# A change to a kernel

A Trainium2 kernel in Tile for eight cores. Each change is traced through the code before it is run; then its result is given, and at the end why.

## The inputs

From the reference program:

~~~python
kernel_name = 'mk_flamingo_gated_d1_seqx_r4_d4dccf'
~~~

The reference program's inputs, by name, type and shape, before any split over the cores:

~~~text
x: bfloat16 [4, 512, 512]
ctx_2048: bfloat16 [4, 1601, 512]
g_xattn: bfloat16 [1]
g_ffn: bfloat16 [1]
L0_ffn_w_gate: bfloat16 [512, 2048]
L0_ffn_w_up: bfloat16 [512, 2048]
L0_ffn_w_down: bfloat16 [2048, 512]
~~~

## The kernel

This version passes the check below.

~~~python
from contextlib import ExitStack
import numpy as np
import ml_dtypes
from concourse import bass, mybir
BF = mybir.dt.bfloat16
F32 = mybir.dt.float32
I32 = mybir.dt.int32
U16 = mybir.dt.uint16
ALU = mybir.AluOpType
ACT = mybir.ActivationFunctionType
ENG = mybir.EngineType
PSUM = bass.MemoryType.PSUM
DEN_LO, DEN_HI = 1e-15, 1e15
SCALE = 1.0 / float(np.sqrt(32.0))
NKC = 13
def input_shard_spec():
    return {
        "x": (("core_a", "core_b"), None, None),
        "ctx_2048": (("core_a", "core_b"), None, None),
    }
def mask_table():
    p = np.arange(128)[:, None]
    pos = np.arange(128)
    tabs = []
    for par in range(2):
        vis = lambda t: (p <= 2 * t[None, :] + par + 1).astype(np.float32)
        m = [np.tile(vis((pos + 32)[:32]), (1, 4)), np.tile(vis((pos - 32)[32:]), (1, 4)), np.tile(vis((pos - 96)[96:]), (1, 4))]
        tabs.append(np.concatenate(m, 1))
    return np.stack(tabs).astype(ml_dtypes.bfloat16)
def tail_mask_table():
    key = np.arange(512)[None, :]
    row = np.arange(128)[:, None]
    return np.stack([np.stack([(key <= 2 * (128 * b + row) + par).astype(np.float32) for b in range(2)])
                     for par in range(2)]).astype(ml_dtypes.bfloat16)
def kernel(tc, ins, outs):
    nc = tc.nc
    x, ctx = ins["x"], ins["ctx_2048"]
    wg, wu, wd = ins["L0_ffn_w_gate"], ins["L0_ffn_w_up"], ins["L0_ffn_w_down"]
    out = outs[0]
    pid = nc.partition_id()
    par = nc.snap(pid % 2)
    table = nc.inline_tensor(mask_table(), name="masks")
    tail_table = nc.inline_tensor(tail_mask_table(), name="tailmasks")
    eye = nc.inline_tensor(np.eye(128, dtype=np.float32).astype(ml_dtypes.bfloat16), name="eye")
    with ExitStack() as es:
        one = es.enter_context(tc.tile_pool(name="one", bufs=1))
        ppool = es.enter_context(tc.tile_pool(name="pp", bufs=4))
        work = es.enter_context(tc.tile_pool(name="work", bufs=2))
        ps3 = es.enter_context(tc.tile_pool(name="ps3", bufs=3, space=PSUM))
        ps1 = es.enter_context(tc.tile_pool(name="ps1", bufs=1, space=PSUM))
        es.enter_context(tc.manual_schedule(engines={ENG.PE, ENG.Activation, ENG.DVE, ENG.SP}))
        xin = one.tile([128, 2, 2, 512], BF, name="xin")
        xv = x.rearrange("o (b p two) d -> p (o b) two d", b=2, two=2)
        C = one.tile([128, NKC, 512], BF, name="C")
        cv = ctx.rearrange("o s d -> (o s) d")
        ident = one.tile([128, 128], BF, name="ident")
        def load_x(eng, b):
            eng.dma_start(out=xin[:, b], in_=xv[:, b])
        def load_c(eng, a, b):
            eng.dma_start(out=C[:, a:b, :], in_=cv[a * 128:b * 128, :].rearrange("(k p) d -> p k d", p=128))
        load_x(nc.sync, 0)
        nc.scalar.dma_start(out=ident[:], in_=eye[:])
        load_c(nc.sync, 0, 2)
        load_c(nc.sync, 2, 4)
        load_c(nc.scalar, 4, 6)
        cst = one.tile([128, 640], BF, name="cst")
        mh = one.tile([128, 1], F32, name="mh")
        nc.gpsimd.memset(mh[:], -0.5)
        zero = one.tile([128, 512], BF, name="zero")
        nc.vector.memset(zero[:], 0.0)
        ones = one.tile([128, 128], BF, name="ones")
        nc.gpsimd.memset(ones[:], 1.0)
        warm2 = one.tile([128, 2], F32, name="warm2")
        nc.scalar.activation(warm2[:], zero[:, 0:2], ACT.Tanh)
        load_c(nc.sync, 6, 8)
        load_c(nc.sync, 8, 10)
        load_c(nc.sync, 10, 12)
        nc.gpsimd.memset(C[64:128, 12, :], 0.0)
        nc.sync.dma_start(out=C[:65, 12, :], in_=cv[1536:1601, :])
        load_x(nc.sync, 1)
        nc.gpsimd.dma_start(out=cst[:], in_=table[:][bass.ds(par, 1)].rearrange("o p f -> (o p) f"))
        gx = one.tile([128, 2], BF, name="gx")
        nc.sync.dma_start(out=gx[:, 0:1], in_=ins["g_xattn"][:].partition_broadcast(128))
        nc.sync.dma_start(out=gx[:, 1:2], in_=ins["g_ffn"][:].partition_broadcast(128))
        Wg = one.tile([128, 4, 2048], BF, name="Wg")
        Wu = one.tile([128, 4, 2048], BF, name="Wu")
        Wd = one.tile([128, 4, 4, 512], BF, name="Wd")
        wgv = wg.rearrange("(k p) i -> p k i", p=128)
        wuv = wu.rearrange("(k p) i -> p k i", p=128)
        wdv = wd.rearrange("(s p c) d -> p s c d", p=128, c=4)
        for s in range(2):
            nc.sync.dma_start(out=Wg[:, 2 * s:2 * s + 2, :], in_=wgv[:, 2 * s:2 * s + 2, :])
            nc.sync.dma_start(out=Wu[:, 2 * s:2 * s + 2, :], in_=wuv[:, 2 * s:2 * s + 2, :])
        for s in range(2):
            nc.sync.dma_start(out=Wd[:, 2 * s:2 * s + 2], in_=wdv[:, 2 * s:2 * s + 2])
        V1 = one.tile([128, NKC, 16, 33], BF, name="V1")
        KT = one.tile([128, 4, NKC * 128], BF, name="KT")
        QT = one.tile([128, 4, 2, 128], BF, name="QT")
        nc.gpsimd.memset(V1[:, 0:12, :, 32:33], 1.0)
        nc.gpsimd.memset(V1[:, 12, :, 32:33], 0.0)
        nc.gpsimd.memset(V1[0:65, 12, :, 32:33], 1.0)
        PZ = [one.tile([128, 2, 4, 128], BF, name=f"PZ{i}") for i in range(2)]
        for z in PZ:
            nc.vector.memset(z[:], 0.0)
        tg = one.tile([128, 2], F32, name="tg")
        def v1_copy(k0, k1):
            nc.gpsimd.tensor_copy(V1[:, k0:k1, :, 0:32], C[:, k0:k1, :].rearrange("p k (h d) -> p k h d", d=32))
        def rsqrt(v, name):
            ve = work.tile([128, 1], F32, name=name + "e")
            nc.vector.tensor_scalar(out=ve[:], in0=v, scalar1=1e-5, scalar2=None, op0=ALU.add)
            r = work.tile([128, 1], F32, name=name + "r")
            rsqrt.last = nc.gpsimd.tensor_tensor(out=r[:], in0=ve[:], in1=mh[:], op=ALU.pow)
            return r
        def ln1(b):
            st = work.tile([128, 6], F32, name="st")
            mv = work.tile([128, 2], F32, name="mv")
            nc.vector.bn_stats(st[:], xin[:, b, bass.ds(par, 1), :].rearrange("p o d -> p (o d)"))
            nc.vector.bn_aggr(mv[:], st[:])
            r = rsqrt(mv[:, 1:2], f"ln1{b}")
            xn = work.tile([128, 512], BF, name="xn")
            nc.vector.tensor_scalar(out=xn[:], in0=xin[:, b, bass.ds(par, 1), :].rearrange("p o d -> p (o d)"), scalar1=mv[:, 0:1], scalar2=r[:, 0:1],
                                    op0=ALU.subtract, op1=ALU.mult)
            return xn
        def q_transposes(xn, pool, tag):
            tp = pool.tile([128, 4, 128], BF, name="tp", tag=tag)
            for k in range(4):
                nc.tensor.transpose(tp[:, k, :], xn[:, k * 128:(k + 1) * 128], ident[:])
            return tp
        def k_transposes(i):
            n = min(2, NKC - 2 * i)
            T = ps1.tile([128, 2, 4, 128], BF, name="T", tag="FAFAFAF"[i])
            for kk in range(n):
                for hc in range(4):
                    nc.tensor.transpose(T[:, kk, hc, :], C[:, 2 * i + kk, hc * 128:(hc + 1) * 128], ident[:])
            return T
        def k_evac(i, T, lo, hi, eng):
            n = min(2, NKC - 2 * i)
            src = T[:, 0:n, lo:hi].rearrange("p k c f -> p c k f")
            dst = KT[:, lo:hi, 2 * i * 128:(2 * i + n) * 128].rearrange("p c (k f) -> p c k f", k=n)
            if eng is nc.scalar:
                nc.scalar.copy(dst, src)
            else:
                eng.tensor_copy(dst, src)
        x1 = [one.tile([128, 512], F32, name=f"x1_{b}") for b in range(2)]
        st2 = [one.tile([128, 4, 6], F32, name=f"st2_{b}") for b in range(2)]
        rc = one.tile([128, 2, 16, 1], F32, name="rc")
        slots = [(b, hc, i) for b in range(2) for hc in range(4) for i in range(10 + 2 * b)]
        rounds = [slots[4 * r:4 * r + 4] for r in range(len(slots) // 4)]
        Ptile, AVtile, jobs = {}, {}, []
        def scores(r):
            S = [ps3.tile([128, 2, 4, 128], F32, name="S", tag="S") for _ in range(2)]
            P = Ptile[r] = ppool.tile([128, 4, 4, 128], BF, name="P")
            for s, (b, hc, k) in enumerate(rounds[r]):
                last = 8 + 2 * b
                parts = ((k, 0, 128, 0),) if k <= last else ((k, 32, 96, 0), (k + 1, 96, 32, 96))
                for kc, q0, n, o in parts:
                    for j in range(4):
                        p = slice(32 * j, 32 * j + 32)
                        nc.tensor.matmul(S[j // 2][:, j % 2, s, o:o + n], KT[p, hc, kc * 128:(kc + 1) * 128], QT[p, hc, b, q0:q0 + n],
                                         start=True, stop=True, skip_group_check=True)
            for i in range(2):
                nc.scalar.activation(P[:, 2 * i:2 * i + 2], S[i][:], ACT.Exp, scale=SCALE)
            for hb, hhc in sorted(set(x[:2] for x in rounds[r])):
                last = 8 + 2 * hb
                plain = [s for s, x in enumerate(rounds[r]) if x[:2] == (hb, hhc) and x[2] < last]
                masked = [s for s, x in enumerate(rounds[r]) if x[:2] == (hb, hhc) and x[2] >= last]
                if plain:
                    jobs.append((2 * r + 1, r, plain, (0, 1)))
                    jobs.append((2 * r + 2, r, plain, (2, 3)))
                if masked:
                    jobs.append((2 * r + 3, r, masked, (0, 1, 2, 3)))
        def masks(r):
            for s, (b, hc, k) in enumerate(rounds[r]):
                if k == 8 + 2 * b:
                    P, z = Ptile[r], PZ[hc % 2]
                    hq = lambda ap: ap.rearrange("p (h q) -> p h q", h=4)
                    pa = P[:, :, s, 0:32]
                    nc.vector.tensor_tensor(out=pa, in0=pa, in1=hq(cst[:, 0:128]), op=ALU.mult)
                    nc.vector.tensor_tensor(out=z[:, 0, :, 32:128], in0=P[:, :, s + 1, 0:96], in1=hq(cst[:, 128:512]), op=ALU.mult)
                    nc.vector.tensor_tensor(out=z[:, 1, :, 96:128], in0=P[:, :, s + 1, 96:128], in1=hq(cst[:, 512:640]), op=ALU.mult)
        def values(t, finish=False):
            closed = False
            while jobs and jobs[0][0] <= t and not (finish and len(jobs[0][3]) < 4):
                _, r, ss, heads = jobs.pop(0)
                b, hc, _ = rounds[r][ss[0]]
                last = 8 + 2 * b
                first = (b, hc) not in AVtile
                if first:
                    AVtile[b, hc] = ps1.tile([128, 4, 33], F32, name="AV", tag="AF"[hc % 2] if b == 0 else "A")
                AV, P, z = AVtile[b, hc], Ptile[r], PZ[hc % 2]
                for s in ss:
                    k = rounds[r][s][2]
                    for kc in (k,) if k <= last else (k, k + 1):
                        for j in heads:
                            lhs = P[:, j, s, :] if kc <= last else z[:, kc - last - 1, j, :]
                            nc.tensor.matmul(AV[:, j, :], lhs, V1[:, kc, hc * 4 + j, :], start=first, stop=(kc == last + 2),
                                             skip_group_check=True)
                            first = False
                if len(heads) == 4:
                    closed = True
                    r = rc[:, b, hc * 4:hc * 4 + 4]
                    nc.vector.reciprocal(r, AV[:, :, 32:33])
                    o1 = work.tile([128, 4, 32], F32, name="o1")
                    nc.vector.tensor_tensor(out=o1[:], in0=AV[:, :, 0:32], in1=r.to_broadcast([128, 4, 32]), op=ALU.mult)
                    sl = slice(hc * 128, (hc + 1) * 128)
                    nc.vector.scalar_tensor_tensor(out=x1[b][:, sl], in0=o1[:].rearrange("p h d -> p (h d)"), scalar=tg[:, 0:1],
                                                   in1=xin[:, b, bass.ds(par, 1), sl].rearrange("p o d -> p (o d)"), op0=ALU.mult, op1=ALU.add)
                    nc.vector.bn_stats(st2[b][:, hc, :], x1[b][:, sl])
            return closed
        def safe_head(b, h, tm, pen):
            hc, j = h // 4, h % 4
            p = slice(32 * j, 32 * j + 32)
            q = QT[p, hc, b, :]
            S = [ps3.tile([128, 2, 512], F32, name="Ssafe", tag="S") for _ in range(2)]
            for i in range(4):
                w = min(512, NKC * 128 - 512 * i)
                nc.tensor.matmul(S[i // 2][:, i % 2, 0:w], q, KT[p, hc, 512 * i:512 * i + w], start=True, stop=True)
            sc = one.tile([128, 1601], F32, name="sc")
            nc.vector.tensor_scalar(out=sc[:, 0:1024], in0=S[0][:].rearrange("p a b -> p (a b)"), scalar1=SCALE, scalar2=None, op0=ALU.mult)
            nc.vector.tensor_scalar(out=sc[:, 1024:1601], in0=S[1][:].rearrange("p a b -> p (a b)")[:, 0:577], scalar1=SCALE, scalar2=None, op0=ALU.mult)
            nc.vector.tensor_tensor(out=sc[:, 1089:1601], in0=sc[:, 1089:1601], in1=tm[:, b], op=ALU.mult)
            nc.vector.tensor_tensor(out=sc[:, 1089:1601], in0=sc[:, 1089:1601], in1=pen[:, b], op=ALU.add)
            mx = work.tile([128, 1], F32, name="mx")
            nc.vector.tensor_reduce(out=mx[:], in_=sc[:], axis=mybir.AxisListType.X, op=ALU.max)
            nm = work.tile([128, 1], F32, name="nm")
            nc.vector.tensor_scalar(out=nm[:], in0=mx[:], scalar1=-1.0, scalar2=None, op0=ALU.mult)
            P = ppool.tile([128, 4, 4, 128], BF, name="P")[:].rearrange("p a b c -> p (a b c)")[:, 0:NKC * 128]
            PT = ppool.tile([128, 4, 4, 128], BF, name="P")[:].rearrange("p a b c -> p (a b) c")
            nc.vector.memset(P[:, 1601:], 0.0)
            nc.scalar.activation(P[:, 0:1601], sc[:], ACT.Exp, bias=nm[:, 0:1])
            for lo, hi in ((0, 8), (8, NKC)):
                T = ps1.tile([128, 8, 128], BF, name="Tsafe", tag="F")
                for k in range(lo, hi):
                    nc.tensor.transpose(T[:, k - lo, :], P[:, k * 128:(k + 1) * 128], ident[:])
                nc.vector.tensor_copy(PT[:, lo:hi], T[:, 0:hi - lo])
            AV = ps1.tile([128, 33], F32, name="AVsafe", tag="A")
            for k in range(NKC):
                nc.tensor.matmul(AV[:], PT[:, k], V1[:, k, h, :], start=(k == 0), stop=(k == NKC - 1))
            r = rc[:, b, h]
            nc.vector.reciprocal(r, AV[:, 32:33])
            o1 = work.tile([128, 32], F32, name="o1s")
            nc.vector.tensor_scalar(out=o1[:], in0=AV[:, 0:32], scalar1=r, scalar2=None, op0=ALU.mult)
            sl = slice(h * 32, (h + 1) * 32)
            nc.vector.scalar_tensor_tensor(out=x1[b][:, sl], in0=o1[:], scalar=tg[:, 0:1],
                                           in1=xin[:, b, bass.ds(par, 1), sl].rearrange("p o d -> p (o d)"), op0=ALU.mult, op1=ALU.add)
            if j == 3:
                nc.vector.bn_stats(st2[b][:, hc, :], x1[b][:, hc * 128:(hc + 1) * 128])
        hT, hs, last_ops = {}, {}, []
        def ffn_stats(b):
            m2 = work.tile([128, 2], F32, name="m2")
            nc.vector.bn_aggr(m2[:], st2[b][:])
            return m2, rsqrt(m2[:, 1:2], "ln2")
        def ffn_in(b, m2, r2):
            h2 = work.tile([128, 512], BF, name="h2")
            nc.vector.tensor_scalar(out=h2[:], in0=x1[b][:], scalar1=m2[:, 0:1], scalar2=r2[:, 0:1],
                                    op0=ALU.subtract, op1=ALU.mult)
            return h2
        def ffn_transpose(b, h2):
            tp = ps1.tile([128, 4, 128], BF, name="tp2", tag="F")
            for k in range(4):
                nc.tensor.transpose(tp[:, k, :], h2[:, k * 128:(k + 1) * 128], ident[:])
            hT[b] = work.tile([128, 4, 128], BF, name="hT")
            nc.vector.tensor_copy(hT[b][:], tp[:])
            hs[b] = [one.tile([128, 4, 128], BF, name=f"hs{b}{s}") for s in range(4)]
        def sparsify(b, s, h, a):
            Q = work.tile([128, 4, 128], BF, name="Q", bufs=3)
            t1 = work.tile([128, 2, 128], BF, name="t1", bufs=3)
            th2 = work.tile([128, 1, 128], BF, name="th2", bufs=3)
            ge = work.tile([128, 4, 128], BF, name="ge", bufs=3)
            tt = nc.vector.tensor_tensor
            eng = nc.vector if s == 3 or (b, s) == (1, 2) else nc.gpsimd
            return [lambda: tt(out=Q[:, 0:4:3, :], in0=a[:, 0:2, :], in1=a[:, 2:4, :], op=ALU.max),
                    lambda: tt(out=Q[:, 1:3, :], in0=a[:, 0:2, :], in1=a[:, 2:4, :], op=ALU.min),
                    lambda: tt(out=t1[:], in0=Q[:, 0:2, :], in1=Q[:, 2:4, :], op=ALU.max),
                    lambda: tt(out=th2[:, 0, :], in0=t1[:, 0, :], in1=t1[:, 1, :], op=ALU.min),
                    lambda: tt(out=ge[:], in0=a[:], in1=th2[:].to_broadcast([128, 4, 128]), op=ALU.is_ge),
                    lambda: eng.tensor_tensor(out=hs[b][s][:], in0=ge[:], in1=h[:], op=ALU.mult)]
        def run(ops):
            for f in ops:
                f()
        def absolute(a, h):
            nc.vector.tensor_scalar(out=a[:].bitcast(U16), in0=h[:].bitcast(U16), scalar1=0x7FFF, scalar2=None, op0=ALU.bitwise_and)
        def gate_up(b, s, wide):
            if wide:
                G = ps3.tile([128, 2, 4, 128], F32, name="Gw", tag="S")[:, 0]
            else:
                G = ps1.tile([128, 4, 128], F32, name="G", tag="F")[:]
            U = ps3.tile([128, 2, 4, 128], F32, name="Uw", tag="S")[:, 0]
            h = work.tile([128, 4, 128], BF, name="h", bufs=3)
            a = work.tile([128, 4, 128], BF, name="a", bufs=3)
            via_act = b == 1 and s < 3
            a1 = work.tile([128, 4, 128], BF if via_act else F32, name="a1b" if via_act else "a1")
            u = work.tile([128, 4, 128], BF, name="u")
            def gate():
                nc.scalar.activation(a1[:], G, ACT.Silu)
            def prod():
                if via_act:
                    nc.scalar.copy(u[:], U)
                    nc.vector.tensor_tensor(out=h[:], in0=a1[:], in1=u[:], op=ALU.mult)
                else:
                    nc.vector.scalar_tensor_tensor(out=h[:], in0=a1[:], scalar=2.0 if b == 0 else 1.0, in1=U, op0=ALU.mult, op1=ALU.mult)
            def mag():
                if b == 0:
                    nc.scalar.activation(a[:], h[:], ACT.Abs)
                else:
                    absolute(a, h)
            def matmuls():
                for ps, W in ((G, Wg), (U, Wu)):
                    for c in range(4):
                        for k in range(4):
                            nc.tensor.matmul(ps[:, c, :], W[:, k, 512 * s + c:512 * s + 512:4], hT[b][:, k, :],
                                             start=(k == 0), stop=(k == 3), skip_group_check=True)
                        yield
            return matmuls(), gate, [prod, mag] + sparsify(b, s, h, a)
        def gate_up_narrow(s, post):
            gu = work.tile([128, 2, 4, 128], BF, name="gu")
            g2 = work.tile([128, 4, 128], BF, name="g2")
            th = work.tile([128, 4, 128], BF, name="th")
            h = work.tile([128, 4, 128], BF, name="h", bufs=3)
            a = work.tile([128, 4, 128], BF, name="a", bufs=3)
            ops = sparsify(0, s, h, a)
            def half(i, F):
                nc.vector.tensor_copy(gu[:, :, 2 * i:2 * i + 2, :], F[:])
                if i == 1:
                    nc.scalar.activation(th[:], gu[:, 0], ACT.Tanh, scale=0.5)
                    nc.gpsimd.tensor_tensor(out=g2[:], in0=gu[:, 0], in1=gu[:, 1], op=ALU.mult)
            def p2():
                nc.vector.scalar_tensor_tensor(out=h[:], in0=th[:], scalar=1.0, in1=g2[:], op0=ALU.add, op1=ALU.mult)
                absolute(a, h)
            def p3():
                for f in ops:
                    f()
            for i in range(2):
                F = ps1.tile([128, 2, 2, 128], F32, name="Fn", tag="F")
                for w, W in enumerate((Wg, Wu)):
                    for c in range(2):
                        for k in range(4):
                            nc.tensor.matmul(F[:, w, c, :], W[:, k, 512 * s + 2 * i + c:512 * s + 512:4], hT[0][:, k, :],
                                             start=(w == 0 and c == 0 and k == 0), stop=(k == 3), skip_group_check=True)
                        if w == 1 and c == 1:
                            post(1, lambda i=i, F=F: half(i, F))
                            if i == 1:
                                post(3, p2)
                                if s == 2:
                                    last_ops.extend(ops)
                                else:
                                    post(4, p3)
                        yield
        def down(b, Y, s, lo, hi):
            for c in range(4):
                nc.tensor.matmul(Y[:, lo:hi], hs[b][s][:, c, :], Wd[:, s, c, lo:hi], start=(s == 0 and c == 0), stop=(s == 3 and c == 3))
        def store(b, every, lo, hi):
            ov = out.rearrange("b (g p two) d -> g p b two d", g=2, two=2)[b]
            src = every.rearrange("p (b t) d -> p b t d", t=2)
            if hi - lo == 512:
                nc.sync.dma_start(out=ov.rearrange("p b t d -> p b (t d)"), in_=src.rearrange("p b t d -> p b (t d)"))
            else:
                for t, eng in enumerate((nc.sync, nc.scalar)):
                    eng.dma_start(out=ov[:, :, t, lo:hi], in_=src[:, :, t, :])
        wp = ps1.tile([128, 512], F32, name="wp", tag="A")
        for i in range(10):
            nc.tensor.matmul(wp[:], zero[:, 0:128], zero[:], start=True, stop=True)
        xn0 = ln1(0)
        ins0 = rsqrt.last.ins
        T = [k_transposes(0), k_transposes(1)]
        k_evac(0, T[0], 0, 1, nc.scalar)
        k_evac(0, T[0], 1, 4, nc.scalar)
        k_evac(1, T[1], 0, 1, nc.vector)
        tp = q_transposes(xn0, ps3, "S")
        nc.vector.tensor_copy(QT[:, 0:1, 0, :], tp[:, 0:1])
        k_evac(1, T[1], 1, 4, nc.scalar)
        scores(0)
        T2 = k_transposes(2)
        T3 = k_transposes(3)
        k_evac(2, T2, 0, 1, nc.vector)
        k_evac(3, T3, 0, 1, nc.vector)
        nc.vector.tensor_copy(QT[:, 1:4, 0, :], tp[:, 1:4])
        k_evac(2, T2, 1, 4, nc.vector)
        k_evac(3, T3, 1, 4, nc.vector)
        with tc.issue_after(ins0):
            for i in range(7):
                v1_copy(2 * i, min(2 * i + 2, NKC))
        n = 2 * len(rounds)
        filler = iter(())
        h2 = {}
        agenda = {}
        now = [0]
        resume = 0
        b1 = lambda t: t > 21
        def post(i, f):
            nonlocal resume
            fs = agenda.setdefault(now[0] + i, [])
            if i == 1:
                fs.insert(0, f)
                resume = now[0] + 2
            else:
                fs.append(f)
        for t in range(n):
            now[0] = t
            if t % 2 == 0 and t >= 2:
                masks(t // 2 - 1)
            for f in agenda.pop(t, []):
                f()
            if t % 2 and t // 2 + 1 < len(rounds):
                scores(t // 2 + 1)
            for i in {1: (4, 5), 4: (6,)}.get(t, ()):
                T[i % 2] = k_transposes(i)
                k_evac(i, T[i % 2], 0, 1, nc.vector)
            for i in {1: (5, 4), 4: (6,)}.get(t, ()):
                k_evac(i, T[i % 2], 1, 4, nc.vector)
            if t < 3:
                continue
            closed = values(t, finish=True)
            if t >= 26:
                for _ in range(2):
                    if t >= resume:
                        next(filler, None)
            if not (closed and b1(t)):
                values(t)
            if 22 <= t <= 23:
                keep = ps1.tile([128, 512], F32, name="keep", tag="F")
                nc.tensor.matmul(keep[:], zero[:, 0:128], zero[:], start=True, stop=True)
            if t == 3:
                nc.scalar.activation(tg[:], gx[:], ACT.Tanh)
                nc.vector.tensor_scalar(out=tg[:, 1:2], in0=tg[:, 1:2], scalar1=0.5, scalar2=None, op0=ALU.mult)
            if t == 7:
                xn1 = ln1(1)
            if t == 14:
                tp = q_transposes(xn1, ps1, "F")
                nc.vector.tensor_copy(QT[:, :, 1, :], tp[:])
            if t == 22:
                h2[0] = ffn_in(0, *ffn_stats(0))
            if t == 25:
                ffn_transpose(0, h2[0])
                def fill0():
                    for s in range(3):
                        yield from gate_up_narrow(s, post)
                filler = fill0()
        rest = [f for t in sorted(agenda) for f in agenda[t]]
        nc.scalar.activation(warm2[:], zero[:, 0:2], ACT.Silu)
        mm, gate, ops3 = gate_up(0, 3, True)
        for _ in range(6):
            next(mm)
        gate()
        masks(len(rounds) - 1)
        rest[0]()
        values(n + 2)
        m2, r2 = ffn_stats(1)
        ok = one.tile([128, 32], F32, name="ok")
        rcf = rc[:].rearrange("p b h o -> p (b h o)")
        nc.vector.tensor_scalar(out=ok[:], in0=rcf, scalar1=1.0 / DEN_HI, scalar2=None, op0=ALU.is_ge)
        ok2 = one.tile([128, 32], BF, name="ok2")
        nc.vector.scalar_tensor_tensor(out=ok2[:], in0=rcf, scalar=1.0 / DEN_LO, in1=ok[:], op0=ALU.is_le, op1=ALU.mult)
        run(last_ops[:2])
        h2[1] = ffn_in(1, m2, r2)
        for _ in mm:
            pass
        Y0 = ps1.tile([128, 512], F32, name="Y0", tag="A")
        down(0, Y0, 0, 0, 512)
        down(0, Y0, 1, 0, 512)
        ffn_transpose(1, h2[1])
        run([f for pair in zip(last_ops[2:], ops3) for f in pair])
        cnt = ps3.tile([128, 32], F32, name="cnt", tag="S")
        nc.tensor.matmul(cnt[:], ones[:], ok2[:], start=True, stop=True)
        tot = one.tile([128, 1], F32, name="tot")
        nc.vector.tensor_reduce(out=tot[:], in_=cnt[:], axis=mybir.AxisListType.X, op=ALU.min)
        mine = one.tile([128, 8], BF, name="mine")
        nc.vector.tensor_scalar(out=mine[:], in0=tot[:].to_broadcast([128, 8]), scalar1=127.5, scalar2=None, op0=ALU.is_lt)
        tg2 = one.tile([128, 1], F32, name="tg2")
        nc.vector.tensor_scalar(out=tg2[:], in0=tg[:, 1:2], scalar1=2.0, scalar2=None, op0=ALU.mult)
        run(ops3[4:])
        pending = []
        def follow(ops):
            nonlocal pending
            run(pending[:-2])
            run([f for pair in zip(ops[:2], pending[-2:]) for f in pair] if pending else ops[:2])
            pending = ops[2:]
        def gu(b, s, wide):
            mm, gate, ops = gate_up(b, s, wide)
            for i, _ in enumerate(mm):
                if i == 3:
                    gate()
            return ops
        follow(gu(1, 0, False))
        mm, gate, ops11 = gate_up(1, 1, True)
        for _ in range(4):
            next(mm)
        gate()
        down(0, Y0, 2, 0, 512)
        for _ in mm:
            pass
        follow(ops11)
        down(0, Y0, 3, 0, 512)
        res0 = one.tile([128, 512], BF, name="res0")
        nc.vector.scalar_tensor_tensor(out=res0[:], in0=Y0[:], scalar=tg[:, 1:2], in1=x1[0][:], op0=ALU.mult, op1=ALU.add)
        every = [one.tile([128, 8, m], BF, name=f"every{i}") for i, m in enumerate((512, 256, 256, 8))]
        with tc.collective(replica_groups=[list(range(8))], shared_outs=[e[:] for e in every], sems=4) as cc:
            def send(i, res):
                inc = cc.remote_dma_broadcast_einops(every[i][:], res, remote_sem=cc.sems[i], repeat="R p f -> S p R f")
                cc.wait_inc(cc.sems[i], inc, acquire=[every[i][:]])
            send(0, res0[:])
            send(3, mine[:])
            store(0, every[0][:], 0, 512)
            for s in range(2, 4):
                follow(gu(1, s, s % 2 == 1))
            run(pending)
            Y1 = [ps1.tile([128, 512], F32, name=f"Y1{i}", tag="AF"[i]) for i in range(2)]
            for q in range(4):
                for i in range(2):
                    down(1, Y1[i], q, 256 * i, 256 * i + 256)
            res1 = one.tile([128, 2, 256], BF, name="res1")
            for i in range(2):
                sl = slice(256 * i, 256 * i + 256)
                nc.vector.scalar_tensor_tensor(out=res1[:, i], in0=Y1[i][:, sl], scalar=tg2[:, 0:1], in1=x1[1][:, sl], op0=ALU.mult, op1=ALU.add)
                send(1 + i, res1[:, i])
                store(1, every[1 + i][:], 256 * i, 256 * i + 256)
        flag = one.tile([1, 1], I32, name="flag")
        nc.vector.tensor_reduce(out=flag[:], in_=every[3][0:1].rearrange("p r o -> p (r o)"),
                                axis=mybir.AxisListType.X, op=ALU.max)
        bad = nc.values_load(flag[0:1, 0:1], min_val=0, max_val=1)
        with tc.If(bad > 0, preferred_fallthrough_block=False):
            tm = one.tile([128, 2, 512], BF, name="tm")
            pen = one.tile([128, 2, 512], F32, name="pen")
            nc.sync.dma_start(out=tm[:], in_=tail_table[:][bass.ds(par, 1)].rearrange("o b p k -> p (o b) k"))
            nc.vector.tensor_scalar(out=pen[:], in0=tm[:], scalar1=10000.0, scalar2=-10000.0, op0=ALU.mult, op1=ALU.add)
            for b in range(2):
                for h in range(16):
                    safe_head(b, h, tm, pen)
                m2, r2 = ffn_stats(b)
                ffn_transpose(b, ffn_in(b, m2, r2))
                for s in range(4):
                    run(gu(b, s, False))
                Y = ps1.tile([128, 512], F32, name="Y", tag="A")
                for s in range(4):
                    down(b, Y, s, 0, 512)
                scale = tg[:, 1:2] if b == 0 else tg2[:, 0:1]
                nc.vector.scalar_tensor_tensor(out=res0[:], in0=Y[:], scalar=scale, in1=x1[b][:], op0=ALU.mult, op1=ALU.add)
                with tc.collective(replica_groups=[list(range(8))], shared_outs=[every[0][:]], sems=1) as cc:
                    inc = cc.remote_dma_broadcast_einops(every[0][:], res0[:], remote_sem=cc.sems[0], repeat="R p f -> S p R f")
                    cc.wait_inc(cc.sems[0], inc, acquire=[every[0][:]])
                store(b, every[0][:], 0, 512)
~~~

## The check

Each version is built for the chip and then run in the instruction-level simulator with its race detector on. The run must end, and the outputs must be finite and agree with the reference within bounds. A version can fail by a data race, a semaphore race, a deadlock, NaN or inf, wrong values, a read of memory that it has not written, or a refusal by the build. The simulator fills memory that was never written with NaN and refuses most reads of bytes that still belong to an earlier tile. Tile gives a tile its slot at its first write; tiles of one tag take their slots in the order in which the code first writes them, while other ready work may be reordered; a deadlock over slots is found when the kernel is built. The race detector takes semaphore waits and drains, with what follows from them, as order. Queue order serves between TensorE's matmuls and transposes, except in the row-tile case below; on another engine it does not order a compute instruction's write after an earlier compute instruction's read, whatever the distance. It also counts as data races, when nothing orders them, two engines on one PSUM bank and 32-partition quadrant, reads included; two matmuls from different row tiles of one tiling mode into one bank and quadrant; and two Pool instructions in which different Q7 cores both read or both write the same 16 partitions, the cores being counted from each operand's start partition. A wait on an engine's compute instruction covers its earlier compute instructions. Most reads of SBUF or PSUM bytes last written under another tensor's name are refused, padding included.

## Change 1, to the kernel above

~~~diff
--- before.py
+++ after.py
@@ -300,7 +300,7 @@
                 else:
                     nc.vector.scalar_tensor_tensor(out=h[:], in0=a1[:], scalar=2.0 if b == 0 else 1.0, in1=U, op0=ALU.mult, op1=ALU.mult)
             def mag():
-                if b == 0:
+                if b == 0 or s < 3:
                     nc.scalar.activation(a[:], h[:], ACT.Abs)
                 else:
                     absolute(a, h)
@@ -401,6 +401,8 @@
                 masks(t // 2 - 1)
             for f in agenda.pop(t, []):
                 f()
+            if t == 21:
+                values(t, finish=True)
             if t % 2 and t // 2 + 1 < len(rounds):
                 scores(t // 2 + 1)
             for i in {1: (4, 5), 4: (6,)}.get(t, ()):
@@ -417,9 +419,9 @@
                         next(filler, None)
             if not (closed and b1(t)):
                 values(t)
-            if 22 <= t <= 23:
-                keep = ps1.tile([128, 512], F32, name="keep", tag="F")
-                nc.tensor.matmul(keep[:], zero[:, 0:128], zero[:], start=True, stop=True)
+            if 18 <= t <= 24:
+                keep = ps1.tile([128, 384], F32, name="keep", tag="A" if t < 21 else "F")
+                nc.tensor.matmul(keep[:], zero[:, 0:128], zero[:, 0:384], start=True, stop=True)
             if t == 3:
                 nc.scalar.activation(tg[:], gx[:], ACT.Tanh)
                 nc.vector.tensor_scalar(out=tg[:, 1:2], in0=tg[:, 1:2], scalar1=0.5, scalar2=None, op0=ALU.mult)
@@ -443,7 +445,6 @@
             next(mm)
         gate()
         masks(len(rounds) - 1)
-        rest[0]()
         values(n + 2)
         m2, r2 = ffn_stats(1)
         ok = one.tile([128, 32], F32, name="ok")
@@ -451,7 +452,7 @@
         nc.vector.tensor_scalar(out=ok[:], in0=rcf, scalar1=1.0 / DEN_HI, scalar2=None, op0=ALU.is_ge)
         ok2 = one.tile([128, 32], BF, name="ok2")
         nc.vector.scalar_tensor_tensor(out=ok2[:], in0=rcf, scalar=1.0 / DEN_LO, in1=ok[:], op0=ALU.is_le, op1=ALU.mult)
-        run(last_ops[:2])
+        rest[0]()
         h2[1] = ffn_in(1, m2, r2)
         for _ in mm:
             pass
@@ -459,7 +460,7 @@
         down(0, Y0, 0, 0, 512)
         down(0, Y0, 1, 0, 512)
         ffn_transpose(1, h2[1])
-        run([f for pair in zip(last_ops[2:], ops3) for f in pair])
+        run([f for pair in zip(last_ops, ops3) for f in pair])
         cnt = ps3.tile([128, 32], F32, name="cnt", tag="S")
         nc.tensor.matmul(cnt[:], ones[:], ok2[:], start=True, stop=True)
         tot = one.tile([128, 1], F32, name="tot")
@@ -468,7 +469,7 @@
         nc.vector.tensor_scalar(out=mine[:], in0=tot[:].to_broadcast([128, 8]), scalar1=127.5, scalar2=None, op0=ALU.is_lt)
         tg2 = one.tile([128, 1], F32, name="tg2")
         nc.vector.tensor_scalar(out=tg2[:], in0=tg[:, 1:2], scalar1=2.0, scalar2=None, op0=ALU.mult)
-        run(ops3[4:])
+        run(ops3[6:])
         pending = []
         def follow(ops):
             nonlocal pending
~~~

### Trace

1. The diff, hunk by hunk.
 - `mag()`: for b = 1, s < 3, tile `a` is written by ScalarE `Abs` instead of the DVE `absolute`. Work tags `a` and `h`, bufs 3.
 - `if t == 21: values(t, finish=True)` now precedes `scores(11)`. It touches `jobs`, `AVtile` and banks A/F.
 - `keep` becomes [128, 384] for t = 18..24, with tag A for 18..20 and F for 21..24. It was F for 22..23.
 - `rest[0]()` moves from before `values(n + 2)` to after `ok2`.
 - `run(last_ops[:2])` goes; `zip(last_ops, ops3)` replaces `zip(last_ops[2:], ops3)`; `run(ops3[6:])` replaces `run(ops3[4:])`.

2. Job queue around t = 21. Slots: 4·10 + 4·12 = 88, so 22 rounds and n = 44. Head group (0,2) holds slots 20..29. Its masked slots 28, 29 are in round 7, due 2·7+3 = 17. That job is pushed before the (0,3) plain jobs of round 7 (due 15, 16), which wait behind it. At t = 17 the finishing call closes (0,2). `b1(17)` is false, so `values(17)` follows: it opens AV(0,3) in F and also runs the round 8 job due 17. Group (0,3) has masked slots 38, 39 in round 9, due 21. Round 10, pushed at t = 19, has plain jobs due 21 and 22.

3. What does the new call at t = 21 execute? The round 9 plain jobs ran at 19 and 20, so the front job is (21, 9, masked, four heads). It passes `not (finish and len(jobs[0][3]) < 4)` and runs. The next front is round 10 plain with two heads, so the loop stops. The later `closed = values(t, finish=True)` finds that same front and returns False. `b1(21)` is `21 > 21`, false, so `values(21)` runs in both versions. Round 10 heads (0,1) then open AV(1,0) in A. The work is the same, only earlier.

4. Are the masked job's inputs ready in that place? `masks(t // 2 - 1)` at t = 20 is `masks(9)`: it writes `P` of round 9 and `z = PZ[1]`. Its exponentials were issued with `scores(9)` at t = 17. All of these precede the new call in code, so Tile's tracking makes PE wait on DVE. Does `scores(11)`, now behind those matmuls on PE, form a cycle? The matmuls need DVE `masks(9)`, which needs ACT Exp 9, which needs PE `scores(9)`. None needs `scores(11)`. The `P` slot for round 11 is that of round 7, last read at t = 17. No cycle.

5. `keep` in tag A, t = 18, 19, 20, one slot. Is an AV tile of tag A still in use? AV(0,2) has its reciprocal and product at t = 17, its last readers. AV(1,0) is first written at t = 21, after the t = 20 `keep`. At t = 18 the round 8 job (18) and at 19 and 20 the round 9 jobs write AV(0,3), which is in F. So first writes in A run AV(0,2), keep, keep, keep, AV(1,0), and no old tile is read after its successor starts. The first `keep` waits for DVE's readers of AV(0,2); those wait only on earlier PE matmuls.

6. `keep` in tag F, t = 21..24. AV(0,3) is closed by the new call at t = 21, and `keep` at t = 21 stands after it. At t = 22 `ffn_stats(0)` reads `st2[0]`, SBUF. At t = 25 `ffn_transpose(0, ...)` takes F for `tp2`, after the t = 24 `keep`. Group (1,0) onward uses tag A only, by `if b == 0 else "A"`, so F stays free. `zero[:, 0:384]` lies inside the [128, 512] tile that DVE memset; 384 fp32 is 1536 bytes, within one bank.

7. Does `keep` spoil accumulation in AV(1,0)? By the Trainium skill's PSUM page, a `first_mm` matmul clears the bits of the whole bank on the quadrants it writes, and later matmuls without it overwrite where the bit is clear. AV(1,0)'s first matmul has `start=first` true with 128 output rows, so all four quadrants are cleared. Columns of heads 1..3 are then overwritten at their first matmul and accumulate after. AV reads cover only columns 0..131, all written by AV's own matmuls, so `keep`'s leftovers are never read. Bank A sees full-height matmuls, so different row tiles do not meet there.

8. Filler and `rest`. Yields: 8 per s. Posts of `half`: made at t = 27, 30, 33, 36, 39, 42, executed one step later. For s = 2 the second half is posted at 42, so `half` runs at 43 and `p2` is set for 45; `last_ops` receives six ops. Entries p2(33), p3(34), p2(39), p3(40) are consumed within the loop. So `rest` holds exactly one function, `p2` of s = 2.

9. Is `p2` still ahead of its consumers? It writes `h` and `a` of s = 2. The consumers are `last_ops`, which formerly started at `run(last_ops[:2])` and now start in the zip. `rest[0]()` stands before `ffn_in(1, ...)` and the zip. Its inputs `th` and `g2` were issued at t = 43, with no later writer of those tags. First writes of `h`: s = 2 in `p2`, then (0,3) in `prod`, the old order. DVE in `values(n + 2)` does not need `p2`.

10. The zip. `last_ops` has 6, `ops3` has prod, mag and six more, 8. Pairs: (Qmax, prod), (Qmin, mag), (t1, Qmax3), (th2, Qmin3), (ge, t1_3), (hs[0][2], th2_3). Then `ops3[6:]` is ge_3 and hs[0][3]. Nothing is dropped or repeated, and each chain keeps its order. `down(0, Y0, 2)` and `down(0, Y0, 3)` come later. `cnt` takes an S slot too: with `Gw` and `Uw` in two of the three, it is the one left by the second tile of `scores(21)`, free after its Exp. `prod` needs matmuls issued by `for _ in mm`, before the zip. `hT[1]` is copied by DVE before the zip and waits on PE transposes fed by `h2[1]`, with no need for `prod`. Y0's s = 0, 1 operands came from `p3` at 34 and 40.

11. ScalarE `Abs` for b = 1. Operands `h` and `a` are written-before-read BF SBUF tiles, and the same call serves b = 0. The ScalarE page lists abs as filler in every table set, and the back end places loads. `Abs` equals the sign-bit clear on finite values. ACT order for (1,0) and (1,1): Silu, copy u, Abs, Silu, copy u, Abs. Does Abs(1,0), ahead of Silu(1,1), block? It needs DVE `h`, which needs ACT's own earlier copy; DVE's preceding ops need nothing later on ACT.

12. Slots of `a`: s = 2, (0,3), (1,0); then (1,1) reuses the first, (1,2) the second, (1,3) the third. The last `a` reader, `ge`, of s = 2 and (0,3) runs before `follow(gu(1, 0, False))`. `ge` of (1,0) is `pending[-2]`, paired with (1,1)'s `prod`, long before (1,3). For s = 2 in the collective, Abs(1,2) sits beside the Silu and copy already on ACT there, ahead of the ACT-queue stores of `store(1, ...)`. The rescue branch runs each op list straight through, also without a cycle.

13. Weighing. The riskiest new access is `keep` in bank A at t = 18..20, between two AV tiles. It closes by the due time 17 of (0,2)'s masked job and 21 of round 10's first. The early `values(21)` closes by the two-head stop, the zip by its 6 + 2 count. No fault is found; the forecast is that the version passes.

Verdict before the run: it passes the check (chance of passing: 90 in 100).

### Result

The version passed the check.

## Why change 1 passed

A near version deadlocked:

~~~text
concourse.bass_interp.DeadlockException: Deadlock detected!
Tile keep_807 (needed by I-808, InstMatmult from kernel.py::424) is waiting for a slot of tag 'A' of pool 'ps1' (bufs=1); all of that tag's slots are held by AV_798.
If the tiles on a line above must be live at the same time, raise bufs= for their tag or give some of them another tag.
Core 0, ins I-809, InstMatmult from kernel.py::196 deadlocked waiting for instruction I-808, InstMatmult from kernel.py::424 to start in instruction I-809
Core 0, ins I-810, InstMatmult from kernel.py::196 deadlocked waiting for instruction I-809, InstMatmult from kernel.py::196 to start in instruction I-810
[cut]
~~~

From that version to this one:

~~~diff
--- before.py
+++ after.py
@@ -421,5 +421,5 @@
                 values(t)
             if 18 <= t <= 24:
-                keep = ps1.tile([128, 384], F32, name="keep", tag="A" if t < 22 else "F")
+                keep = ps1.tile([128, 384], F32, name="keep", tag="A" if t < 21 else "F")
                 nc.tensor.matmul(keep[:], zero[:, 0:128], zero[:, 0:384], start=True, stop=True)
             if t == 3:
~~~

The place where the change could most easily have broken is the seven `keep` matmuls, which enter tag A between two AV tiles, and tag F between AV(0,3) and `tp2`, of a `bufs=1` pool. At t = 17 the masked job of group (0,2), due 17, closes its AV tile in tag A. For t = 18, 19 and 20 the `values` calls write only AV(0,3), in tag F, so tag A is free for `keep`. At t = 21 the new call closes AV(0,3), and then `values(21)` runs round 10's first job, due 21. That job opens AV(1,0) in tag A. From then on `"A" if t < 21 else "F"` sends `keep` to F, which no other tile enters until `ffn_transpose(0, h2[0])` at t = 25.

The near version had `t < 22`, so the `keep` of t = 21 asked for A. Its message names `keep_807` waiting while `AV_798` holds the only slot. The `keep` of t = 21 is the only one whose tag differs between the two versions, and the AV tile open in A at that step is AV(1,0). The matmuls that would finish that AV tile stand behind `keep` in PE's order, and I-809 waits for I-808 to start, so neither side moves. The deciding rule comes from the code and the message: a one-slot tag cannot be given to a new tile while an open tile still has uses queued behind the new tile's first write. The simulator pass says nothing about a chip.

The trace in hindsight. The forecast was right. Steps 2, 3 and 5 decided it: (0,2) closes at 17, round 10's first job is due 21, and AV(1,0) therefore enters tag A only after the t = 20 `keep`. Recounts agree: 88 slots, 22 rounds, n = 44; `p2` of s = 2 is posted at 42 for 45, so `rest` holds one function; six `last_ops` pair with the first six of eight `ops3`, leaving two for `ops3[6:]`. The pass settles the slot order in A and F and the moved `rest[0]()` for the simulator. The near version's deadlock confirms that t = 21 is the boundary.

To carry over. When filler matmuls borrow the slot of a one-buffer PSUM tag between two accumulators, work out from the job due times the exact step at which the next accumulator is first written, and check that the filler's last use of that tag comes before it.
